# A change to a kernel

A Trainium2 kernel in raw Bass. Each change is traced through the code before it is run; then its result is given, and at the end why.

## The inputs

From the reference program:

~~~python
kernel_name = 'mk_adaln_d1_jaxref_r8_56bee1'
~~~

The reference program's inputs, by name, type and shape:

~~~text
L0_attn_x: float32 [1, 2048, 256]
L0_attn_q_w: float32 [256, 256]
L0_attn_k_w: float32 [256, 256]
L0_attn_v_w: float32 [256, 256]
L0_attn_g_w: float32 [256, 256]
L0_attn_out_w: float32 [256, 256]
L0_attn_fc1_w: float32 [256, 1024]
L0_attn_fc1_b: float32 [1024]
L0_attn_fc2_w: float32 [1024, 256]
L0_attn_fc2_b: float32 [256]
L0_attn_retn_norm_w: float32 [256]
L0_attn_final_norm_w: float32 [256]
L0_ffn_gate_w: float32 [16, 256]
L0_ffn_expert_gate_up: float32 [16, 352, 256]
L0_ffn_expert_down: float32 [16, 256, 176]
L0_ffn_shared_gate_up: float32 [1408, 256]
L0_ffn_shared_down: float32 [256, 704]
L0_ffn_shared_gate_vec: float32 [1, 256]
L0_c: float32 [1, 256]
L0_wmod: float32 [256, 1536]
~~~

## The kernel

This version passes the check below. Parts that the changes do not touch are left out, as marked.

~~~python
from contextlib import ExitStack
from dataclasses import dataclass
import numpy as np
import concourse.bass as bass
from concourse import mybir
F32 = mybir.dt.float32
F32R = mybir.dt.float32r
ALU = mybir.AluOpType
ACT = mybir.ActivationFunctionType
AX = mybir.AxisListType
P = 128
N = 2048
E = 256
KB = E // P
NT = N // P
H = 16
DH = E // H
PAIRS = H // 2
STRIP = 32
F = 1024
FB = F // P
NX = 16
NR = NX + 1
TOPK = 4
I = 176
IT = I - P
GU = 2 * I
SI = 704
SBLOCKS = 6
SFULL = SI // P
SREST = SI - SFULL * P
HROWS = P // 2
ETILES = N * TOPK // P + NX
EUSED = ETILES - 1
ROW = E + 4
SPARE = N * TOPK
REGION = N + P
EMPTY = NX * REGION
G = 512
NG = N // G
TPG = G // P
EARLY = NT - TPG - 2
RESULT_QUEUES = 4
# ... lines 44 to 47 left out
def shape_tables():
# ... lines 49 to 64 left out
    return {
        "t_trig": np.ascontiguousarray(trig.reshape(NT, P, 2, 2 * E)).astype(f32), "t_norm": tiled(norm),
        "t_causal": np.triu(np.ones((P, P), f32)), "t_smask": np.ascontiguousarray(state_mask).astype(f32),
        "t_parity": np.stack([1 - odd, odd], axis=1).astype(f32),
        "t_ident": np.eye(P, dtype=f32),
        "t_before": np.ascontiguousarray(np.broadcast_to(np.tril(np.ones((NX, NX), f32), -1)[None], (P, NX, NX))),
        "t_later": np.triu(np.ones((P, P), f32), 1),
        "t_route": np.concatenate([np.broadcast_to(np.concatenate([REGION * np.arange(NX, dtype=f32), P * np.arange(NX, dtype=f32),
# ... lines 73 to 82 stand in the diff
RING1 = 4
@dataclass
class Stage:
    sync: object
# ... lines 87 to 90 left out
    done: dict
# ... lines 92 to 101 left out
def build(nc, io, out):
    ctx = ExitStack()
    dram = {n: nc.dram_tensor(n, shape, F32, kind="Internal").ap() for n, shape in (
        ("dispatched", (EMPTY + RESULT_QUEUES * P, ROW)), ("results", (N * TOPK + (4 + NX) * P, E)), ("x3_rows", (N, E)), ("x4_rows", (N, E)))}
    with ctx:
        scopes = [ctx]
        home = {}
        def sb(name, shape, dt=F32, side="left"):
            size = 4 * int(np.prod(shape[1:]))
            tensor = scopes[-1].enter_context(nc.sbuf_tensor(name, shape, dt, side=side))
            home[name] = nc.sbuf_base - size if side == "left" else nc.sbuf_top
            return tensor
# ... lines 114 to 123 left out
        def wait(eng, s, value):
            if isinstance(value, int) and value <= 0:
                return
            eng.wait_ge(s, value)
        bank = [ctx.enter_context(nc.psum_tensor(f"bank{b}", [P, 512], F32)) for b in range(8)]
        ident = sb("ident", [P, P])
        neghalf, eps = sb("neghalf", [P, H]), sb("eps", [P, H])
        gb = sb("gb", [P, E])
# ... lines 132 to 134 left out
        s_filled = nc.alloc_semaphore("filled")
        s_down = nc.alloc_semaphore("down_in")
        late = ctx.enter_context(ExitStack())
        with ExitStack() as routed:
            with ExitStack() as attended:
# ... lines 140 to 145 left out
                place = [nc.sbuf_base + 31 & ~31]
# ... lines 147 to 149 left out
                def at(name, shape, dt=F32):
                    offset = place[0]
                    place[0] = offset + 4 * int(np.prod(shape[1:])) + 31 & ~31
                    return nc.alloc_sbuf_tensor_at(name, shape, dt, offset=offset)
# ... lines 154 to 157 left out
                rows = sb("rows", [P, NT, ROW], side="right")
# ... lines 159 to 161 left out
                logits = sb("logits", [P, NT, NR], side="right")
# ... lines 163 to 165 left out
                ebefore = sb("ebefore", [P, NX, NX], side="right")
# ... lines 167 to 195 left out
            place = [home["modb"]]
# ... lines 197 to 209 left out
            experts = experts_and_combine(nc, io, sem, wait, alone, bank, ident, gb, weights, tile_expert, tile_row, wgu, rows, dram,
# ... lines 211 to 232 left out
def attention(nc, io, sb, sem, wait, alone, bank, ident, neghalf, eps, modb, gb, h_all, x2T, wf1, wf2, wmod, w2_32):
# ... lines 234 to 257 left out
    hT = [sb(f"hT_{n}", [P, 2, KB, P], F32R) for n in ("hi", "lo")]
# ... lines 259 to 261 left out
    sg = sb("sg", [P, 2, E])
# ... lines 263 to 276 left out
    S = {n: sem("s_" + n) for n in names}
# ... lines 278 to 324 left out
        def load_table(dst, name, landed="tables"):
# ... lines 326 to 333 left out
        for table in TABLES:
# ... lines 335 to 543 left out
        def step(name, ins):
            count[name] = count.get(name, 0) + 1
            ins.then_inc(S[name], 1)
            dve.wait_ge(S[name], count[name])
# ... lines 548 to 737 left out
    def tensor(pe, mlp):
# ... lines 739 to 804 left out
        def project_qk(t, p):
            pe.wait_ge(S["hT_lo"], per(1, t))
            for k in range(KB):
                mm = product3(b_qk[:, :], [a[:, p, k, :] for a in hT], [w[:, k, 0:512] for w in wq], k == 0, k == KB - 1)
            mm.then_inc(S["qk_ps"], 1)
        def project_vg(t, p):
            wait(pe, S["m1"], per(1, t - 1))
            for k in range(KB):
                mm = product3(b_vg[:, :], [a[:, p, k, :] for a in hT], [w[:, k, 512:1024] for w in wq], k == 0, k == KB - 1)
            mm.then_inc(S["vg_ps"], 1)
        def attend(t, p):
            for pair in ((2, 1), (0, 3)):
                pe.wait_ge(S[f"m{pair[0]}"], per(1, t))
                pe.wait_ge(S[f"m{pair[1]}"], per(1, t))
                for c in range(KB):
                    for row in pair:
                        for e in range(2):
                            h = 8 * c + 2 * row + e
                            strip = STRIP * (h % 4)
                            mm = nc.tensor.matmul(b_o[strip:strip + STRIP, (h // 4) * P:(h // 4) * P + P], vpad[:, p, h, :],
# ... lines 825 to 831 left out
        def state_update(t, p):
            for a in range(2):
                mm = nc.tensor.matmul(b_st[:, a * 8 * (DH + 1):(a + 1) * 8 * (DH + 1)],
# ... lines 835 to 910 left out
def mlp(nc, io, sem, wait, alone, bank, ident, neghalf, modb, h_all, x2T, wf1, wf2, act1, a1, near, early, h3T,
        rows, logits, order, chosen, before_tile, ebefore, wsg, dram, s_filled, before):
    b1, b2, wr, xt, res, (st6, mv, ve, rstd), xn, hT32, fill, spare = near
    RING = RING1
# ... lines 915 to 921 left out
    S = {n: sem("m_" + n) for n in names}
# ... lines 923 to 933 left out
    def chunk(n):
        cols = slice(n * GU, n * GU + GU)
        return stage[:, n % 2, :, :], [w[:, :, cols] for w in wsg]
# ... lines 937 to 1020 left out
    def scalar(act):
        for g in range(1, NG):
            for b in range(FB):
                gelu(g, b)
                if g == 1 and b < SCH:
                    st, dst = chunk(b)
# ... lines 1027 to 1030 left out
    def split(g, b):
        dve, n = nc.vector, g * FB + b
        dve.wait_ge(S["a_hi"], n + 1)
        nc.vector.tensor_tensor(a1[1][:, b % RING, :], act1[:, b % 2, :], a1[0][:, b % RING, :].bitcast(F32), ALU.subtract).then_inc(S["a_lo"], 1)
    ahead.split = lambda b: split(0, b)
    def vector(dve):
# ... lines 1037 to 1039 left out
        for g in range(1, NG):
            for b in range(FB):
                if g == 1 and 0 < b <= SCH:
                    st, dst = chunk(b - 1)
                    dve.wait_ge(S["w_hi"], b)
                    nc.vector.tensor_tensor(dst[1], st, dst[0].bitcast(F32), ALU.subtract).then_inc(S["w_lo"], 1)
# ... lines 1046 to 1069 left out
    def first_product(g, b):
# ... lines 1071 to 1077 left out
        for k in range(KB):
            m = slice(b * P, b * P + P)
            for i, (wn, xn_) in enumerate(((0, 0), (0, 1), (1, 0))):
                mm = nc.tensor.matmul(hidden[b % 2][:, :], wf1[wn][:, k, m], x2T[xn_][:, k, cols],
                                      start=(k == 0 and i == 0), stop=(k == KB - 1 and i == 2))
        mm.then_inc(S["f_ps"], 1)
    def second_product(g, b):
# ... lines 1085 to 1094 left out
        for i in range(TPG):
            dst = outs[g % 2][i // 2][:, (i % 2) * E:(i % 2) * E + E]
            cols = slice(i * P, i * P + P)
            for j, (an, wn) in enumerate(((0, 0), (0, 1), (1, 0))):
                mm = nc.tensor.matmul(dst, a1[an][:, b % RING, cols], wf2[wn][:, b, :],
# ... lines 1100 to 1144 left out
def normalised_rows(nc, sem, wait, alone, neghalf, ident, modb, h_all, near, early, h3T, rows, logits, order, chosen, before_tile,
# ... lines 1146 to 1149 left out
    sp, pool, act, dve, pe = nc.sync, nc.gpsimd, nc.scalar, nc.vector, nc.tensor
    later = first > 0
    S = S if S else {n: sem("n_" + n) for n in ROW_STEPS}
# ... lines 1153 to 1228 left out
            nc.vector.tensor_tensor(before_tile[:, t + n + 1, :], before_tile[:, t + n, :], chosen[:, t + n, :], ALU.add).then_inc(S["before"], 1)
# ... lines 1230 to 1236 left out
    def route(g, i):
# ... lines 1238 to 1240 left out
        for k in range(KB):
            mm = nc.tensor.matmul(b_lg[:, 0:NR], hT32[:, p, k, :], wr[:, k, :], start=(k == 0), stop=(k == KB - 1))
        mm.then_inc(S["lg_ps"], 1)
    return Rows(S, store, inverse_std, evacuate, add_residual, stats, centre, modulate, low_part, keep_logits, compare, choose, transpose_h3, route)
def shared_and_dispatch(nc, io, sb, sem, wait, alone, bank, gb, weights, tile_expert, tile_row, h3T, rows, logits,
                        order, chosen, before_tile, ebefore, wsg, wgu, dram, s_filled, s_down, home, last):
    INT = mybir.dt.int32
    NB, LAST = SBLOCKS, SBLOCKS - 1
    HALF = NT // 2
    bank = [bank[n] for n in (0, 3, 5, 7, 1, 4, 2, 6)]
    LG = NG - 1
    RING, SKEW = 3, 2
    wsd = [sb(f"wsd_{n}", [P, NB, E], F32R) for n in ("hi", "lo")]
    hid = sb("hid", [P, 2, G])
    a1 = [sb(f"s_a1_{n}", [P, RING, G], F32R) for n in ("hi", "lo")]
    stage = sb("stage", [P, 2, 2, E])
    wsd_raw = nc.alloc_sbuf_tensor_at("wsd_raw", [P, NB, E], F32, offset=home["wsd_lo"])
    wda_raw = nc.alloc_sbuf_tensor_at("wda_raw", [P, NX, E], F32, offset=home["h3T_lo"])
    wda = [nc.alloc_sbuf_tensor_at(f"wda_{n}", [P, NX, E], F32R, offset=home[f"h3T_{n}"]) for n in ("hi", "lo")]
    x4, sh = sb("s_x4", [P, TPG, E]), sb("sh", [P, 2, E])
# ... lines 1261 to 1272 stand in the diff
    late_slots, slot32, ez = ebefore[:, EARLY:NT, :], weights, chosen
# ... lines 1274 to 1284 stand in the diff
    outs = [bank[4:6], bank[6:8]]
    NCHUNKS = 3
    x3_tiles = dram["x3_rows"].rearrange("(t p) e -> t p e", p=P)
    x4_tiles = dram["x4_rows"].rearrange("(t p) e -> t p e", p=P)
    def groups(body):
        for g in range(NG):
            body(g, g % 2)
    def chunk(n):
        b = 2 * n
        return (io["shared_d"][b * P:(b + 2) * P, :].rearrange("(b p) n -> p b n", p=P),
                wsd_raw[:, b:b + 2, :], [w[:, b:b + 2, :] for w in wsd])
    DOWN = NCHUNKS + NX
    PAIRED = [(e // 2) * 2 + (e % 2) * NX // 2 for e in range(NX // 2)]
    def pieces(g, b):
# ... lines 1299 to 1301 left out
    def piece(n):
        if n < DOWN:
            e = n - NCHUNKS
            return wgu[2][:, :, e, :], [w[:, :, e, :] for w in wgu[0:2]], S[f"gu_in{e // 4}"], 16 * 4
        d = n - DOWN
# ... lines 1307 to 1312 stand in the diff
            sp.dma_start(st, src).then_inc(S[f"down_in{n}"], 16)
        experts_gu = io["expert_gu"].rearrange("(k p) e n -> e p k n", p=P)
        def load_piece(n):
            st, _, landed, _ = piece(n)
            src = experts_gu[n - NCHUNKS, :, :, :] if n < DOWN else io["expert_d"][0:P, PAIRED[n - DOWN]:PAIRED[n - DOWN] + 2, :]
            sp.dma_start(st, src).then_inc(landed, 16)
        def load_x3(g, i):
            wait(sp, S[f"x4_out{i}"], g * 16)
            sp.dma_start(x4[:, i, :], x3_tiles[g * TPG + i, :, :]).then_inc(S[f"x_in{i}"], 16)
        def store_x4(g, i):
            sp.wait_ge(S["x4"], g * TPG + i + 1)
# ... lines 1324 to 1332 stand in the diff
                for d in (2 * g - 2, 2 * g - 1):
                    load_piece(DOWN + d)
                for n in range(TPG):
                    store_x4(g - 1, n)
            for i in range(TPG):
                load_x3(g, i)
            if g in (1, 2):
                if g == 1:
# ... lines 1341 to 1346 stand in the diff
                for i in range(TPG):
                    sp.wait_ge(last.S[f"row_out{i}"], 16)
                for e in range(NX):
# ... lines 1350 to 1363 stand in the diff
        for i in range(TPG):
            sp.wait_ge(S["x4"], NT - TPG + i + 1)
            sp.dma_start(x4_tiles[NT - TPG + i, :, :], x4[:, i, :]).then_inc(S[f"x4_out{i}"], 16)
    def gpsimd(pool):
        nc.gpsimd.memset(rows[:, :, E:ROW], 0.0).then_inc(S["pad"], 1)
        nc.gpsimd.memset(ones[:, :], 1.0).then_inc(S["ones"], 1)
        pool.wait_ge(S["pad"], 1)
        pool.wait_ge(s_filled, 16)
        def low_down(n):
            _, st, dst = chunk(n)
            pool.wait_ge(S["w_hi"], n + 1)
            nc.gpsimd.tensor_tensor(dst[1], st, dst[0].bitcast(F32), ALU.subtract).then_inc(S["wd_lo"], 1)
        PACE = 4
        sent = [0]
        def number(k, tiles):
            for t in tiles:
                wait(pool, s_sent[t], 16 * k)
            cols = slice(tiles[0], tiles[-1] + 1)
            nc.gpsimd.tensor_copy(rows[:, cols, E:E + 1].bitcast(INT), dest[:, k, cols].unsqueeze(2)).then_inc(S["col"], 1)
        def send(k, tiles, numbered, ready):
            pool.wait_ge(S["col"], numbered)
            pool.wait_ge(S["slots"], ready)
            for t in tiles:
                if sent[0] % PACE == 0:
                    pool.wait_ge(S["g_ps"], sent[0] // PACE + 1)
                sent[0] += 1
                pool.indirect_dma_start(out=dram["dispatched"], out_offset=bass.IndirectOffsetOnAxis(ap=slot[:, k, t:t + 1], axis=0),
                                        in_=rows[:, t, :], in_offset=None).then_inc(s_sent[t], 16)
        near, far = range(0, EARLY // 2), range(EARLY // 2, EARLY)
# ... lines 1393 to 1399 stand in the diff
        last.inverse_std(LG, 2)
        last.inverse_std(LG, 3)
        low_down(1)
# ... lines 1403 to 1405 left out
        for k in range(1, TOPK):
# ... lines 1407 to 1412 left out
        done = 2 * TOPK
# ... lines 1414 to 1424 left out
    def scalar(act, experts):
        def split(st, dst, landed, count):
            act.wait_ge(landed, count)
            nc.scalar.copy(dst[0], st).then_inc(S["w_hi"], 1)
# ... lines 1429 to 1432 left out
        def high_down(n):
            _, st, dst = chunk(n)
# ... lines 1435 to 1458 left out
        def body(g, q):
            for b in range(3 if g == 0 else 0, NB):
                silu(g, b)
                if g == LG and b == LAST:
                    experts.high_x(0)
                high(g, b)
                if g == 0 and b == NB - 1:
                    exponentials()
                for n in pieces(g, b):
# ... lines 1468 to 1473 stand in the diff
        dve.wait_ge(S["fc2"], per(NB, g))
        wait(dve, S["x4"], per(1, t - 2))
        nc.vector.scalar_tensor_tensor(sh[:, p, :], outs[q][i // 2][:, (i % 2) * E:(i % 2) * E + E], sgate[:, bass.ds(t, 1)],
                                       gb[:, :], ALU.mult, ALU.mult).then_inc(S["sh"], 1)
    def add_last(i):
# ... lines 1479 to 1481 left out
        nc.gpsimd.tensor_tensor(x4[:, i, :], sh[:, p, :], x4[:, i, :], ALU.add).then_inc(S["x4"], 1)
    def scale_last(i):
        scale_shared(LG, i, LG % 2)
    def vector(dve, experts):
        def low(st, dst, n):
            dve.wait_ge(S["w_hi"], n + 1)
            nc.vector.tensor_tensor(dst[1], st, dst[0].bitcast(F32), ALU.subtract).then_inc(S["w_lo"], 1)
        done = [0]
        def chain(ins):
            done[0] += 1
            ins.then_inc(S["chain"], 1)
            dve.wait_ge(S["chain"], done[0])
        def flat(x):
            return x[:, :, :].rearrange("p t e -> p (t e)")
        def ascending(lo, hi):
            span = slice(lo * NX, hi * NX)
# ... lines 1498 to 1504 stand in the diff
            dve.wait_ge(S["first"], 1)
            ascending(0, EARLY)
        def rank_late():
            ascending(EARLY, NT)
            dve.wait_ge(S["rank_ps"], 2)
            ranked = b_rank[:, 0:(NT - EARLY) * NX].rearrange("p (t e) -> p t e", e=NX)
            chain(nc.vector.tensor_tensor(late_slots, ranked, region.unsqueeze(1).broadcast_to([P, NT - EARLY, NX]), ALU.add))
        def slots(k, late):
            tiles = slice(EARLY, NT) if late else slice(0, EARLY)
# ... lines 1514 to 1516 left out
            nc.vector.tensor_copy(slot[:, k, tiles], slot32[:, k, tiles]).then_inc(S["slots"], 1)
        def tiles_begun():
            dve.wait_ge(S["count_ps"], 1)
            nc.vector.tensor_tensor(first_free[:, :], b_count[0:1, NX:2 * NX], region[0:1, :], ALU.add).then_inc(S["free"], 1)
# ... lines 1521 to 1524 left out
            nc.vector.tensor_copy(lane[:, :, 0], lane_expert.broadcast_to([P, 2])).then_inc(S["marks"], 1)
            nc.vector.tensor_scalar(lane[:, :, 1], begun[:, 0:2], float(P), lane_row, ALU.mult, ALU.add).then_inc(S["marks"], 1)
# ... lines 1527 to 1531 left out
                nc.vector.tensor_scalar(marks[:, c, :], tile_no, position[:, c:c + 1], starts[:, c:c + 1], ALU.is_equal, ALU.mult).then_inc(S["marks"], 1)
        def experts_of_tiles():
            dve.wait_ge(S["tiles_ps"], 1)
            nc.vector.tensor_scalar(tile_expert[0:1, :], b_count[0:1, 0:ETILES], NX - 1.0, None, ALU.min).then_inc(S["tiles"], 1)
            chain(nc.vector.scalar_tensor_tensor(which[:, :], b_count[0:1, ETILES:2 * ETILES], 0.0, empty_row, ALU.is_ge, ALU.mult))
            nc.vector.scalar_tensor_tensor(tile_row[0:1, :], b_count[0:1, ETILES:2 * ETILES], float(EMPTY), which[:, :], ALU.add, ALU.add).then_inc(S["tiles"], 1)
        def less_best():
            chain(nc.vector.tensor_reduce(best[:, :], logits[:, :, 0:NX], AX.X, ALU.max))
            nc.vector.tensor_tensor(ez[:, :, :], logits[:, :, 0:NX], best[:, :].unsqueeze(2).broadcast_to([P, NT, NX]), ALU.subtract).then_inc(S["ez"], 1)
# ... lines 1541 to 1550 left out
            nc.vector.tensor_tensor(weights[:, :, :], weights[:, :, :], wrec[:, :].unsqueeze(1).broadcast_to([P, TOPK, NT]), ALU.mult).then_inc(S["weighed"], 1)
# ... lines 1552 to 1556 left out
                nc.vector.tensor_tensor(hid[:, b % 2, :], hid[:, b % 2, :], up_b[b % 2][:, :], ALU.mult).then_inc(S["hid"], 1)
            else:
                nc.vector.tensor_tensor(hid[0:HROWS, b % 2, :], hid[HROWS:P, b % 2, :], gate_b[b % 2][HROWS:P, :], ALU.mult).then_inc(S["hid"], 1)
# ... lines 1560 to 1573 left out
            nc.vector.tensor_tensor(x4[:, i, :], sh[:, p, :], x4[:, i, :], ALU.add).then_inc(S["x4"], 1)
# ... lines 1575 to 1635 left out
        def body(g, q):
            if g == 0:
                first_blocks()
            for b in range(3 if g == 0 else 0, NB):
# ... lines 1640 to 1643 left out
                if g == LG and b == LAST:
                    experts.low_x(0)
                low_hidden(g, b)
                route(g, b)
# ... lines 1648 to 1653 stand in the diff
            width = len(tiles) * NX
            cols = slice(tiles[0], tiles[-1] + 1)
            nc.tensor.matmul(b_rank[:, 0:width], ones[:, :], before_tile[:, cols, :], start=True, stop=False)
# ... lines 1657 to 1663 stand in the diff
            for c, t in enumerate((0, HALF, 1, HALF + 1)):
                nc.tensor.matmul(b_count[:, c:c + 1], before_tile[:, t:t + HALF, :], ones[:, 0:1], start=True, stop=True)
            nc.tensor.matmul(b_count[0:1, NX:2 * NX], ones[:, 0:1], before_tile[:, NT, :], start=True, stop=True).then_inc(S["count_ps"], 1)
            ranks(range(EARLY, NT))
        def starts_before():
            pe.wait_ge(S["starts"], 1)
            pe.wait_ge(S["free"], 1)
            nc.tensor.matmul(b_count[:, 4:6], later[:, :], starts[:, :], start=True, stop=False, skip_group_check=True)
            nc.tensor.matmul(b_count[:, 5:6], ones[:, :], starts[:, 0:1], start=False, stop=True, skip_group_check=True).then_inc(S["base_ps"], 1)
        def tiles_in_order():
            pe.wait_ge(S["marks"], 4)
            for n in range(2):
                for c in range(2):
                    mm = nc.tensor.matmul(b_count[0:1, n * ETILES:(n + 1) * ETILES], lane[:, c, n:n + 1], marks[:, c, :], start=(c == 0), stop=(c == 1))
            mm.then_inc(S["tiles_ps"], 1)
        def first_product(g, b):
            n = g * NB + b
            cols = bass.ds(g * G, G)
            for part, dst, done in ((0, gate_b, "g_ps"), (SFULL * P, up_b, "u_ps")):
# ... lines 1683 to 1686 left out
                for k in range(KB):
                    for i, (wn, xn_) in enumerate(((0, 0), (0, 1), (1, 0))):
                        mm = nc.tensor.matmul(dst[b % 2][:, :], wsg[wn][:, k, start:start + P], h3T[xn_][:, k, cols],
                                              start=(k == 0 and i == 0), stop=(k == KB - 1 and i == 2))
                mm.then_inc(S[done], 1)
        def second_product(g, b, q):
# ... lines 1693 to 1701 left out
                    pe.wait_ge(S["tiles"], 2)
            for i in range(TPG):
                dst = outs[q][i // 2][:, (i % 2) * E:(i % 2) * E + E]
                for an, wn in ((0, 0), (0, 1), (1, 0)) if b < LAST else ((0, 0), (0, 1)):
                    mm = nc.tensor.matmul(dst, a1[an][:, b % RING, i * P:i * P + P], wsd[wn][:, b, :],
# ... lines 1707 to 1729 left out
        starts_before()
        def body(g, q):
            for b in range(NB if g else 0):
# ... lines 1733 to 1749 stand in the diff
    bank = [bank[n] for n in (0, 3, 5, 7, 1, 4, 2, 6)]
    XR, YR = 16, RESULT_QUEUES
    TROWS = P // 2
    place = [0]
    def at(name, shape, dt=F32):
        offset = place[0] + 31 & ~31
        place[0] = offset + 4 * int(np.prod(shape[1:]))
        return nc.alloc_sbuf_tensor_at(name, shape, dt, offset=offset)
    wda = before["wda"]
    FIRST = 4
    place[0] = home["table"]
    xe = [at(f"xe{r}", [P, ROW]) for r in range(FIRST - 1)]
    assert place[0] <= home["counted"]
    xe.append(nc.alloc_sbuf_tensor_at("xe_first", [P, ROW], F32, offset=home["logits"]))
# ... lines 1764 to 1785 stand in the diff
    res_tiles = dram["results"][0:N * TOPK, :].rearrange("(t p k) e -> t p k e", k=TOPK, p=P)
# ... lines 1787 to 1799 stand in the diff
        return (j - r % YR) * (16 // YR) + 16
    def t_count(t, c):
        return (t - c) * (16 // CR) + 16
    def token_tile(step, first):
        return (step - first) // FRESH if step >= first and (step - first) % FRESH == 0 else None
# ... lines 1805 to 1814 stand in the diff
        for t in range(STEPS):
            body(t, t % XR, lambda lag, t=t: 0 <= t - lag < EUSED)
    LOADED, SUMMED, GATED, ADDED, STORED = WHOLE + XR, WHOLE + 10, WHOLE + 15, WHOLE + 16, WHOLE + 18
    LATE = NT - CR
    def results_sent(eng, t):
        for i in range(YR):
            last = t * FRESH + WHOLE - 1 - i
            eng.wait_ge(s_sent[last % YR], sent(last, last))
    def sync(sp):
        sp.wait_ge(before["tiles"], 2)
        sp.wait_ge(before["weighed"], 1)
        def load_results(t, c):
            wait(sp, s_total, t - CR + 1)
            sp.dma_start(x4t[:, c, :], x4_tiles[t, :, :]).then_inc(s_x4[c], 16)
            results_sent(sp, t)
            if t < NT - 1:
                sp.dma_start(ys[:, c, :, :], res_tiles[t, :, :, :]).then_inc(s_ys[c], 16)
# ... lines 1832 to 1840 stand in the diff
                row = sp.value_load(tile_row[0:1, bass.ds(j, 1)], min_val=0, max_val=EMPTY + (YR - 1) * P)
                sp.dma_start(xe[r][:, 0:E + 1], dispatched[bass.ds(row, P), 0:E + 1]).then_inc(s_in[r], 16)
            if j == 7:
                before["store_last"](sp)
# ... lines 1845 to 1852 stand in the diff
        pipeline(body)
        for t in range(token_tiles(LOADED), NT):
            load_results(t, t % CR)
    def gpsimd(pool):
        pool.wait_ge(before["weighed"], 1)
# ... lines 1858 to 1869 stand in the diff
            pool.indirect_dma_start(out=dram["results"], out_offset=bass.IndirectOffsetOnAxis(ap=xe[r][:, E:E + 1].bitcast(INT), axis=0),
                                    in_=yb[:, r % YR, :], in_offset=None).then_inc(s_sent[r % YR], 16)
        def apply_gate(t, c):
            pool.wait_ge(s_sum, per(TOPK, t))
            nc.gpsimd.tensor_tensor(ys[:, c, 0, :], ys[:, c, 0, :], gb[:, :], ALU.mult).then_inc(s_gated, 1)
        def add_rest(t, c):
# ... lines 1876 to 1878 left out
            nc.gpsimd.tensor_tensor(total[:, c, :], ys[:, c, 0, :], x4t[:, c, :], ALU.add).then_inc(s_total, 1)
# ... lines 1880 to 1894 left out
        for r in range(YR):
            pool.wait_ge(s_sent[r], sent_in_all(r))
    def high_x(j, p):
        act = nc.scalar
        act.wait_ge(S["xT_ps"], per(1, j))
        wait(act, S["gu_ps"], per(1, j - 2))
        nc.scalar.copy(xT[0][:, p, :, :], t_bank[p][:, 0:E]).then_inc(S["x_hi"], 1)
    def low_x(j, p):
        dve = nc.vector
        dve.wait_ge(S["x_hi"], per(1, j))
        nc.vector.tensor_tensor(xT[1][:, p, :, :].rearrange("p k s -> p (k s)"), t_bank[p][:, 0:E],
# ... lines 1906 to 1918 stand in the diff
            nc.scalar.activation(sg[:, p, :], gu_bank[p][:, 0:I], ACT.Silu).then_inc(S["sg"], 1)
        def high_h(j, p, q):
            act.wait_ge(S["hT_ps"], per(1, j))
            wait(act, S["y_ps"], per(1, j - 4))
            nc.scalar.copy(hT[0][:, q, :], hT_bank[p][:, 0:2 * P]).then_inc(S["h_hi"], 1)
        def result(j, r):
            act.wait_ge(S["y_ps"], per(1, j))
            wait(act, s_sent[r % YR], sent(j - YR, r))
            nc.scalar.copy(yb[:, r % YR, :], y_bank[r % 2][:, 0:E]).then_inc(S["y"], 1)
# ... lines 1928 to 1930 left out
        def body(j, r, live):
            if live(0) and j > 0: high_x(j, r % 2)
            if live(1): silu(j - 1, (r - 1) % 2)
# ... lines 1934 to 1941 stand in the diff
        pipeline(body)
        for t in range(token_tiles(STORED), NT):
            if t == NT - 2:
                act.wait_ge(s_total, NT - CR)
                results_sent(act, NT - 1)
                act.dma_start(ys[:, (NT - 1) % CR, 2:TOPK, :], res_tiles[NT - 1, :, 2:TOPK, :]).then_inc(s_half, 16)
            store(t, t % CR)
# ... lines 1949 to 1958 stand in the diff
            dve.wait_ge(S["sg"], per(1, j))
            wait(dve, S["hT_ps"], per(1, j - 2))
            nc.vector.tensor_tensor(hx[:, p, 0:P], sg[:, p, 0:P], gu_bank[p][:, I:I + P], ALU.mult)
            twice = hx[:, p, P:2 * P].rearrange("p (n c) -> p n c", n=2)[:, :, 0:IT]
            nc.vector.tensor_tensor(twice, sg[:, p, P:I].unsqueeze(1).broadcast_to([P, 2, IT]),
                                    gu_bank[p][:, I + P:GU].unsqueeze(1).broadcast_to([P, 2, IT]), ALU.mult).then_inc(S["hx"], 1)
        def low_h(j, p, q):
            dve.wait_ge(S["h_hi"], per(1, j))
            nc.vector.tensor_tensor(hT[1][:, q, :], hT_bank[p][:, 0:2 * P], hT[0][:, q, :].bitcast(F32), ALU.subtract).then_inc(S["h_lo"], 1)
        def combine(t, c, k):
# ... lines 1969 to 1975 left out
            nc.vector.scalar_tensor_tensor(ys[:, c, 0, :], ys[:, c, k, :], weights[:, k, bass.ds(t, 1)], ys[:, c, 0, :], ALU.mult, ALU.add).then_inc(s_sum, 1)
        def finish(t, c):
            dve.wait_ge(s_sum, per(TOPK, t))
            dve.wait_ge(s_gated, t)
            dve.wait_ge(s_total, t)
            nc.vector.tensor_tensor(ys[:, c, 0, :], ys[:, c, 0, :], gb[:, :], ALU.mult).then_inc(s_gated, 1)
# ... lines 1982 to 1984 left out
            nc.vector.tensor_tensor(total[:, c, :], ys[:, c, 0, :], x4t[:, c, :], ALU.add).then_inc(s_total, 1)
        def body(j, r, live):
            if live(0) and j > 0: low_x(j, r % 2)
            if live(1): product(j - 1, (r - 1) % 2)
            if live(2): low_h(j - 2, r % 2, (r - 2) % 4)
# ... lines 1990 to 1997 stand in the diff
                    combine(t, t % CR, k)
                    if k == TOPK - 1 and t >= LATE:
                        finish(t, t % CR)
        pipeline(body)
        for t in range(NT):
            for k in range(TOPK):
                if t >= token_tiles(SUMMED + k):
                    combine(t, t % CR, k)
                    if k == TOPK - 1 and t >= LATE:
                        finish(t, t % CR)
    pe = nc.tensor
    def transpose_x(j, r):
        if j == 0:
            pe.wait_ge(before["tiles"], 2)
# ... lines 2012 to 2024 left out
    def gate_up(j, p, e):
        pe.wait_ge(S["x_lo"], per(1, j))
        wait(pe, S["hx"], per(1, j - 2))
        for k in range(KB):
            for i, (xn_, wn) in enumerate(((0, 0), (0, 1), (1, 0))):
                mm = nc.tensor.matmul(gu_bank[p][:, 0:GU], xT[xn_][:, p, k, :], wgu[wn][:, k, e, :],
                                      start=(k == 0 and i == 0), stop=(k == KB - 1 and i == 2))
        mm.then_inc(S["gu_ps"], 1)
    def transpose_h(j, p):
        if j == 0:
            pe.wait_ge(before["sh"], NT - TPG)
        pe.wait_ge(S["hx"], per(1, j))
        wait(pe, S["h_lo"], per(1, j - 2))
        for k in range(2):
            tr = nc.tensor.transpose(hT_bank[p][:, k * P:k * P + P], hx[:, p, k * P:k * P + P], ident[:, :])
        tr.then_inc(S["hT_ps"], 1)
    def down(j, r, e):
        p = r % 2
        pe.wait_ge(S["h_lo"], per(1, j))
        wait(pe, S["y"], per(1, j - 2))
# ... lines 2045 to 2059 stand in the diff
            if n == 0:
                down(f, f % XR, expert(f % XR))
        if live(2): transpose_h(j - 2, r % 2)
        for f in finished(j)[1:]:
            down(f, f % XR, expert(f % XR))
    def one_step(t):
# ... lines 2066 to 2072 stand in the diff
        'L0_attn_fc1_b', 'L0_attn_fc2_w', 'L0_attn_fc2_b', 'L0_attn_retn_norm_w', 'L0_attn_final_norm_w', 'L0_c', 'L0_wmod']
def kernel(**inputs):
    import concourse.bacc as _bacc
    from concourse.bass_utils import run_bass_kernel_spmd as _run
# ... lines 2077 to 2080 left out
    arrays["qkvg"] = np.ascontiguousarray(np.concatenate([inputs[f"L0_attn_{w}_w"] for w in "qkvg"], axis=1))
# ... lines 2082 to 2093 left out
    io = {n: nc.dram_tensor(n, a.shape, mybir.dt.from_np(a.dtype), kind="ExternalInput").ap() for n, a in arrays.items()}
# ... lines 2095 to 2098 left out
~~~

## The check

Each version is built for the chip and then run in the instruction-level simulator with its race detector on. The run must end, and the outputs must be finite and agree with the reference within bounds. A version can fail by a data race, a semaphore race, a deadlock, NaN or inf, wrong values, a read of memory that it has not written, or a refusal by the build. The simulator fills memory that was never written with NaN and refuses most reads of bytes that still belong to an earlier tile.

## Change 1, to the kernel above

~~~diff
--- before.py
+++ after.py
@@ -73,10 +73,10 @@
                                                                    np.arange(ETILES, dtype=f32), np.arange(NT * NX) % NX > 0]).astype(f32)[None],
                                                    (P, 2 * NX + ETILES + NT * NX)),
                                    np.stack([s % NX, REGION * (s % NX) - EMPTY], axis=1).astype(f32),
-                                   np.broadcast_to((P * (np.arange(ETILES) % RESULT_QUEUES)).astype(f32)[None], (P, ETILES))], axis=1),
+                                   np.broadcast_to((P * (np.arange(ETILES) % RESULT_QUEUES)).astype(f32)[None], (P, ETILES)),
+                                   (SPARE + (4 + np.arange(NX))[None, :] * P + s[:, None]).astype(np.int32).view(f32)], axis=1),
         "t_dest": ((np.arange(NT)[None, None, :] * P + s[:, None, None]) * TOPK + np.arange(TOPK)[None, :, None]).astype(np.int32),
         "t_spare": (SPARE + np.arange(4)[None, :] * P + s[:, None]).astype(np.int32),
-        "t_unfilled": (SPARE + (4 + np.arange(NX))[None, :] * P + s[:, None]).astype(np.int32),
     }
 def per(count, t):
     return t * count + count
@@ -1261,12 +1261,13 @@
     sgate = sb("sgate", [P, NT])
     later, ones = sh[:, 0, 0:P], sh[:, 0, P:2 * P]
     ROUTE = 2 * NX + ETILES + NT * NX
-    table = sb("table", [P, ROUTE + 2 + ETILES])
+    UNFILLED = ROUTE + 2 + ETILES
+    table = sb("table", [P, UNFILLED + NX])
     empty_row = table[0:1, ROUTE + 2:ROUTE + 2 + ETILES]
     lane_expert, lane_row = table[:, ROUTE:ROUTE + 1], table[:, ROUTE + 1:ROUTE + 2]
     same_row = table[:, 2 * NX + ETILES:2 * NX + ETILES + NT * NX]
     region, steps, tile_no = table[:, 0:NX], table[:, NX:2 * NX], table[:, 2 * NX:2 * NX + ETILES]
-    dest, unfilled = sb("dest", [P, TOPK, NT], INT), sb("unfilled", [P, NX], INT)
+    dest = sb("dest", [P, TOPK, NT], INT)
     best = sb("best", [P, NT])
     pick, slot = sb("pick", [P, NT, NX]), sb("slot", [P, TOPK, NT], INT)
     early_slots = nc.alloc_sbuf_tensor_at("early_slots", [P, EARLY, NX], F32, offset=home["fill"])
@@ -1274,11 +1275,14 @@
     counted, begun, starts, position, lane = sb("counted", [P, 4]), sb("begun", [P, 4]), sb("starts", [P, 2]), sb("position", [P, 2]), sb("lane", [P, 2, 2])
     above = pick[:, 0:4, :]
     which = pick[0:1, 0:ETILES // NX, :].rearrange("p t e -> p (t e)")
+    hold = nc.alloc_sbuf_tensor_at("hold", [P, 2, 2, E], F32R, offset=home["ebefore"])
+    wdt = nc.alloc_sbuf_tensor_at("wdt", [P, NX, ROW], F32R, offset=home["rows"])
+    UNITS, SOON = NX // 2, EARLY // 2
     marks = sh[:, 1, 0:2 * ETILES].rearrange("p (c n) -> p c n", n=ETILES)
     first_free = sb("first_free", [1, NX], INT)
     wsum, wrec = sb("wsum", [P, NT]), sb("wrec", [P, NT])
     names = """tab_in ones down_in0 down_in1 down_in2 gu_in0 gu_in1 gu_in2 gu_in3 wd_in0 wd_in1 wd_in2 wd_in3 w_hi wd_lo w_lo z_ps g_ps u_ps act hid a_hi a_lo fc2 x_in0 x_in1 x_in2 x_in3 sh x4 x4_out0 x4_out1 x4_out2 x4_out3
-        chain ez exps rank_ps count_ps base_ps tiles_ps first slots pad col tiles free starts marks weighed""".split()
+        chain ez exps rank_ps count_ps base_ps tiles_ps first slots pad col tiles free starts marks weighed rest_in rest_hi rest_top rest_lo""".split()
     S = {n: sem("r_" + n) for n in names}
     s_sent = [sem(f"r_sent{t}") for t in range(NT)]
     gate_b, up_b, b_rank, b_count = bank[0:2], bank[2:4], bank[6], bank[7]
@@ -1307,6 +1311,25 @@
         e = PAIRED[d]
         return (wda_raw[:, e:e + 2, :] if d < NX // 2 - 2 else stage[:, d % 2, :, :], [w[:, e:e + 2, :] for w in wda],
                 S[f"wd_in{d // 2}"], 16 * 2)
+    def split_rest(u):
+        act, pair = nc.scalar, slice(2 * u, 2 * u + 2)
+        if u == 0:
+            act.wait_ge(S["weighed"], 1)
+            act.wait_ge(s_down, 16)
+        if u == SOON:
+            act.wait_ge(S["rest_in"], 16)
+        wait(act, S["rest_lo"], u - 1)
+        nc.scalar.copy(hold[HROWS:P, u % 2, :, :], rows[HROWS:P, pair, 0:E]).then_inc(S["rest_hi"], 1)
+        nc.scalar.copy(wdt[0:HROWS, pair, 0:E], rows[0:HROWS, pair, 0:E]).then_inc(S["rest_top"], 1)
+    def low_rest(u):
+        dve, pair = nc.vector, slice(2 * u, 2 * u + 2)
+        dve.wait_ge(S["rest_hi"], u + 1)
+        nc.vector.tensor_tensor(wdt[HROWS:P, pair, 0:E], rows[HROWS:P, pair, 0:E], hold[HROWS:P, u % 2, :, :].bitcast(F32),
+                                ALU.subtract).then_inc(S["rest_lo"], 1)
+    def load_rest(sp):
+        sp.dma_start(rows[:, EARLY:NX, 0:E], io["expert_rest"][:, EARLY:NX, :]).then_inc(S["rest_in"], 16)
+    def rest_units(g, b):
+        return {2: (0,), 3: (1,), 4: (2,), 5: (3, 4)}.get(b, ()) if g == LG else ()
     def sync(sp):
         def load_down(n):
             src, st, _ = chunk(n)
@@ -1324,9 +1347,7 @@
             sp.dma_start(x4_tiles[g * TPG + i, :, :], x4[:, i, :]).then_inc(S[f"x4_out{i}"], 16)
         def fill_up(e):
             row = sp.value_load(first_free[0:1, e:e + 1], min_val=0, max_val=EMPTY)
-            sp.dma_start(dram["dispatched"][bass.ds(row, P), 0:E], gb[:, :]).then_inc(s_filled, 16)
-            with nc.allow_non_contiguous_dma(reason="one index per row"):
-                sp.dma_start(dram["dispatched"][bass.ds(row, P), E:E + 1].bitcast(INT), unfilled[:, e:e + 1]).then_inc(s_filled, 16)
+            sp.dma_start(dram["dispatched"][bass.ds(row, P), 0:E + 1], table[:, UNFILLED + e - E:UNFILLED + e + 1]).then_inc(s_filled, 16)
         def body(g, q):
             if g:
                 sp.wait_ge(S["g_ps"], NB * g)
@@ -1341,6 +1362,10 @@
                     sp.wait_ge(S["free"], 1)
                 for e in range(NX // 2 * (g - 1), NX // 2 * g):
                     fill_up(e)
+            if g == 2:
+                for t in range(EARLY):
+                    sp.wait_ge(s_sent[t], 16 * TOPK)
+                sp.dma_start(rows[:, 0:EARLY, 0:E], io["expert_rest"][:, 0:EARLY, :]).then_inc(s_down, 16)
             if g == 0:
                 sp.wait_ge(S["slots"], TOPK)
                 sp.wait_ge(last.S["x3_out"], 16 * TPG)
@@ -1350,14 +1375,14 @@
                     load_piece(NCHUNKS + e)
                 for d in (NX // 2 - 2, NX // 2 - 1):
                     load_piece(DOWN + d)
-        for dst, name in ((later, "t_later"), (table, "t_route"), (dest, "t_dest"), (unfilled, "t_unfilled")):
+        for dst, name in ((later, "t_later"), (table, "t_route"), (dest, "t_dest")):
             sp.dma_start(dst[tuple([slice(None)] * len(dst.shape))], io[name]).then_inc(S["tab_in"], 16)
         for n in range(NCHUNKS):
             load_down(n)
         for i in range(TPG):
             last.store(NT - TPG + i, i)
         groups(body)
-        sp.wait_ge(s_filled, 16 * (1 + 2 * NX))
+        sp.wait_ge(s_filled, 16 * (1 + NX))
         for t in range(NT):
             sp.wait_ge(s_sent[t], 16 * TOPK)
     def store_last(sp):
@@ -1393,7 +1418,7 @@
         near2, far2 = range(EARLY, EARLY + 3), range(EARLY + 3, NT)
         last.inverse_std(LG, 0)
         last.inverse_std(LG, 1)
-        pool.wait_ge(S["tab_in"], 64)
+        pool.wait_ge(S["tab_in"], 48)
         number(0, near)
         number(0, far)
         low_down(0)
@@ -1468,6 +1493,8 @@
                     if n >= DOWN + NX // 2 - 2:
                         act.wait_ge(S["g_ps"], NB * NG)
                     split(*piece(n))
+                for u in rest_units(g, b):
+                    split_rest(u)
         groups(body)
     def scale_shared(g, i, q):
         dve, t, p = nc.vector, g * TPG + i, i % 2
@@ -1498,7 +1525,7 @@
             chain(nc.vector.tensor_tensor_scan(flat(order)[:, span], same_row[:, span], flat(chosen)[:, span], 0.0, ALU.mult, ALU.add))
             chain(nc.vector.tensor_tensor(order[:, lo:hi, :], order[:, lo:hi, :], chosen[:, lo:hi, :], ALU.mult))
         def rank_early():
-            dve.wait_ge(S["tab_in"], 64)
+            dve.wait_ge(S["tab_in"], 48)
             dve.wait_ge(S["rank_ps"], 1)
             ranked = b_rank[:, 0:EARLY * NX].rearrange("p (t e) -> p t e", e=NX)
             nc.vector.tensor_tensor(early_slots[:, :, :], ranked, region.unsqueeze(1).broadcast_to([P, EARLY, NX]), ALU.add).then_inc(S["first"], 1)
@@ -1648,6 +1675,8 @@
                 for n in pieces(g, b):
                     st, dst, _, _ = piece(n)
                     low(st, dst, n)
+                for u in rest_units(g, b):
+                    low_rest(u)
         groups(body)
     def tensor(pe, experts):
         def ranks(tiles):
@@ -1657,7 +1686,7 @@
             nc.tensor.matmul(b_rank[:, 0:width], later[:, :], chosen[:, cols, :], start=False, stop=True).then_inc(S["rank_ps"], 1)
         def early_ranks():
             pe.wait_ge(S["ones"], 1)
-            pe.wait_ge(S["tab_in"], 64)
+            pe.wait_ge(S["tab_in"], 48)
             ranks(range(EARLY))
         def count():
             pe.wait_ge(last.S["before"], 2 + TPG)
@@ -1733,17 +1762,16 @@
                 first_product(g, b)
                 if g == 1 and b == 0:
                     tiles_in_order()
-                if g == LG and b == LAST:
-                    experts.step(0)
                 if b >= SKEW:
                     second_product(g, b - SKEW, q)
                 else:
                     second_product(g - 1, NB - SKEW + b, 1 - q)
         groups(body)
         second_product(LG, LAST - 1, LG % 2)
-        experts.step(1)
+        experts.step(0)
         second_product(LG, LAST, LG % 2)
-    done = dict(S, store_last=store_last, wda=wda, pieces=NX + NX // 2, scale_last=scale_last, add_last=add_last)
+    done = dict(S, store_last=store_last, wda=wda, pieces=NX + NX // 2, scale_last=scale_last, add_last=add_last, wdt=wdt,
+                split_rest=split_rest, low_rest=low_rest, load_rest=load_rest, soon=SOON, units=UNITS)
     return Stage(sync, gpsimd, scalar, vector, tensor, done)
 def experts_and_combine(nc, io, sem, wait, alone, bank, ident, gb, weights, tile_expert, tile_row, wgu, rows, dram, s_down, out, home, before):
     INT = mybir.dt.int32
@@ -1764,22 +1792,20 @@
     place[0] = home["wsg_lo"]
     xe += [at(f"xe{r}", [P, ROW]) for r in range(FIRST, XR)]
     xT = [at(f"xT_{n}", [P, 2, KB, P], F32R) for n in ("hi", "lo")]
-    place[0] = home["hid"]
-    wdt = at("wdt", [P, NX, E], F32R)
-    place[0] = home["ebefore"]
     sg, hx = at("e_sg", [P, 2, I]), at("hx", [P, 2, 2 * P])
-    assert place[0] <= home["logits"]
+    assert place[0] <= home["ebefore"]
+    wdt = before["wdt"]
     place[0] = home["wsd_hi"]
     hT = [at(f"e_hT_{n}", [P, 4, 2 * P], F32R) for n in ("hi", "lo")]
     yb = at("yb", [P, YR, E])
-    names = "w_hi w_lo w_lo2 zero xT_ps x_hi x_lo gu_ps sg hx hT_ps h_hi h_lo y_ps y".split()
+    names = "zero xT_ps x_hi x_lo gu_ps sg hx hT_ps h_hi h_lo y_ps y".split()
     S = {n: sem("e_" + n) for n in names}
     s_in = [sem(f"e_in{r}") for r in range(XR)]
     s_sent = [sem(f"e_sent{r}") for r in range(YR)]
     CR = 4
     s_ys, s_x4, s_out = [[sem(f"c_{n}{c}") for c in range(CR)] for n in ("ys", "x4", "out")]
     s_sum, s_gated, s_total, s_half = sem("c_sum"), sem("c_gated"), sem("c_total"), sem("c_half")
-    ys = nc.alloc_sbuf_tensor_at("ys", [P, CR, TOPK, E], F32, offset=home["rows"])
+    ys = nc.alloc_sbuf_tensor_at("ys", [P, CR, TOPK, E], F32, offset=home["hid"])
     x4t = nc.alloc_sbuf_tensor_at("x4t", [P, CR, E], F32, offset=home["stage"])
     total = nc.alloc_sbuf_tensor_at("total", [P, CR, E], F32, offset=home["s_x4"])
     x4_tiles = dram["x4_rows"].rearrange("(t p) e -> t p e", p=P)
@@ -1787,13 +1813,8 @@
     out_tiles = out.rearrange("a (t p) e -> (a t) p e", p=P)
     t_bank, gu_bank, hT_bank, y_bank = bank[0:2], bank[2:4], bank[4:6], bank[6:8]
     dispatched = dram["dispatched"]
-    NCH = 4
     LAG = 4
-    EASY = 3
     ahead = Ahead()
-    def chunk(n):
-        c = slice(4 * n, 4 * n + 4)
-        return rows[:, c, 0:E], wdt[:, c, :]
     def sent_in_all(r):
         return (EUSED - r + YR - 1) // YR * 16
     def sent(j, r):
@@ -1805,10 +1826,8 @@
     def token_tiles(first):
         return (STEPS - 1 - first) // FRESH + 1
     def finished(step):
-        if step <= LAG + 1:
-            return [0, 1] if step == LAG + 1 else []
         if step < EUSED - 1:
-            return [step - LAG]
+            return [step - LAG] if step >= LAG else []
         return [EUSED - 1 - LAG, EUSED - LAG] if step == EUSED - 1 else [step - LAG + 1]
     STEPS = EUSED + LAG - 1
     def pipeline(body):
@@ -1832,9 +1851,8 @@
             else:
                 sp.dma_start(ys[:, c, 0:2, :], res_tiles[t, :, 0:2, :]).then_inc(s_ys[c], 16)
         def body(j, r, live):
-            if j == 2:
-                sp.dma_start(rows[:, :, 0:E], io["expert_rest"]).then_inc(s_down, 16)
             if j == FIRST:
+                before["load_rest"](sp)
                 sp.wait_ge(before["g_ps"], SBLOCKS * NG)
             if live(0):
                 wait(sp, s_sent[r % YR], sent(j - XR, r))
@@ -1845,8 +1863,6 @@
             if j == LOADED - 1:
                 for i in range(TPG):
                     sp.wait_ge(before[f"x4_out{i}"], 16 * NG)
-                sp.wait_ge(S["w_lo"], EASY)
-                sp.wait_ge(S["w_lo2"], NCH - EASY)
             t = token_tile(j, LOADED)
             if t is not None:
                 load_results(t, t % CR)
@@ -1858,12 +1874,6 @@
         nc.gpsimd.memset(hx[:, :, :], 0.0).then_inc(S["zero"], 1)
         for i in range(TPG):
             before["add_last"](i)
-        pool.wait_ge(before["x4"], NT)
-        for n in range(EASY, NCH):
-            pool.wait_ge(S["w_hi"], n + 1)
-            st, dst = chunk(n)
-            nc.gpsimd.tensor_tensor(dst[TROWS:P], st[TROWS:P], dst[TROWS:P].bitcast(F32), ALU.subtract).then_inc(S["w_lo2"], 1)
-        pool.wait_ge(S["w_lo2"], NCH - EASY)
         def send(j, r):
             pool.wait_ge(S["y"], per(1, j))
             alone(pool)
@@ -1906,13 +1916,6 @@
                                 xT[0][:, p, :, :].bitcast(F32).rearrange("p k s -> p (k s)"), ALU.subtract).then_inc(S["x_lo"], 1)
     ahead.high_x, ahead.low_x = lambda j: high_x(j, j % 2), lambda j: low_x(j, j % 2)
     def scalar(act):
-        def high_w(n):
-            if n == 0:
-                act.wait_ge(s_down, 16)
-                act.wait_ge(before["fc2"], SBLOCKS * NG)
-            st, dst = chunk(n)
-            nc.scalar.copy(dst, st).then_inc(S["w_hi"], 1)
-        act.wait_ge(before["weighed"], 1)
         def silu(j, p):
             act.wait_ge(S["gu_ps"], per(1, j))
             wait(act, S["hx"], per(1, j - 2))
@@ -1934,8 +1937,9 @@
             if live(2): high_h(j - 2, r % 2, (r - 2) % 4)
             for f in finished(j):
                 result(f, f % XR)
-            if 1 <= j <= NCH:
-                high_w(j - 1)
+            u = before["soon"] + j - 1
+            if j >= 1 and u < before["units"]:
+                before["split_rest"](u)
             t = token_tile(j, STORED)
             if t is not None:
                 store(t, t % CR)
@@ -1949,10 +1953,6 @@
         for c in range(CR):
             act.wait_ge(s_out[c], 16 * (NT // CR))
     def vector(dve):
-        def low_w(n):
-            dve.wait_ge(S["w_hi"], n + 1)
-            st, dst = chunk(n)
-            nc.vector.tensor_tensor(dst[TROWS:P], st[TROWS:P], dst[TROWS:P].bitcast(F32), ALU.subtract).then_inc(S["w_lo"], 1)
         def product(j, p):
             if j == 0:
                 dve.wait_ge(S["zero"], 1)
@@ -1990,8 +1990,9 @@
             if 1 <= j <= 2:
                 before["scale_last"](2 * j - 2)
                 before["scale_last"](2 * j - 1)
-            if 2 <= j < 2 + EASY:
-                low_w(j - 2)
+            u = before["soon"] + j - 1
+            if j >= 1 and u < before["units"]:
+                before["low_rest"](u)
             for k in range(TOPK):
                 t = token_tile(j, SUMMED + k)
                 if t is not None:
@@ -2045,15 +2046,15 @@
         for i, (hn, wn) in enumerate(((0, 0), (0, 1), (1, 0))):
             nc.tensor.matmul(y_bank[p][:, 0:E], hT[hn][:, r % 4, 0:P], wda[wn][:, e, :], start=(i == 0), stop=False)
         for hn in range(2):
-            mm = nc.tensor.matmul(y_bank[p][:, 0:E], hT[hn][:, r % 4, P:2 * P], wdt[:, e, :], start=False, stop=(hn == 1))
+            mm = nc.tensor.matmul(y_bank[p][:, 0:E], hT[hn][:, r % 4, P:2 * P], wdt[:, e, 0:E], start=False, stop=(hn == 1))
         mm.then_inc(S["y_ps"], 1)
     def step(j, r, live):
         if live(0): load_expert(j, r)
         if live(0): transpose_x(j, r)
         if live(1): gate_up(j - 1, (r - 1) % 2, expert((r - 1) % XR))
-        if j == LAG + 1:
-            pe.wait_ge(S["w_lo"], EASY)
-            pe.wait_ge(S["w_lo2"], NCH - EASY)
+        if j == LAG:
+            pe.wait_ge(before["rest_lo"], before["units"])
+            pe.wait_ge(before["rest_top"], before["units"])
             pe.wait_ge(before["w_lo"], before["pieces"])
             pe.wait_ge(before["sh"], NT)
         for n, f in enumerate(finished(j)):
@@ -2066,7 +2067,7 @@
         step(t, t % XR, lambda lag: 0 <= t - lag < EUSED)
     ahead.step = one_step
     def tensor(pe):
-        for t in range(2, STEPS):
+        for t in range(1, STEPS):
             one_step(t)
     return Stage(sync, gpsimd, scalar, vector, tensor, S, ahead)
 _INS = ['L0_attn_x', 'L0_attn_out_w', 'L0_attn_fc1_w',
~~~

### Trace

1. Hunks in order.
- `t_route` gains NX int columns viewed as f32; `t_unfilled` goes.
- `table` widens to UNFILLED + NX; `unfilled` tensor goes.
- New `hold` at home["ebefore"], `wdt` at home["rows"]; semaphores rest_in, rest_hi, rest_top, rest_lo.
- New `split_rest`, `low_rest`, `load_rest`, `rest_units`.
- `fill_up` becomes one DMA from `table`.
- SP at g == 2 waits for early sends and loads `rows[:, 0:EARLY, 0:E]`, incrementing s_down.
- tab_in waits 64 become 48; the s_filled wait becomes 16 * (1 + NX).
- ACT and DVE bodies call the rest units in the last group.
- `experts.step(0)` moves after `second_product(LG, LAST - 1)`; `step(1)` goes to the expert stage.
- `sg`, `hx` follow `xT` in the wsg_lo chain; `ys` moves to home["hid"].
- NCH/EASY, `high_w`, `low_w`, w_hi/w_lo/w_lo2 and the Pool subtraction go; `finished` changes; PE waits at j == LAG; the tensor loop starts at 1.

2. Table widths. ETILES = 64 + 16 = 80, ROUTE = 32 + 80 + 256 = 368, UNFILLED = 450, width 466. The concatenation gives 368 + 2 + 80 + 16 = 466. For e = 0, `table[:, UNFILLED + e - E:UNFILLED + e + 1]` is 194:451, 257 columns; for e = 15 it is 209:466. All are inside and written by the table DMA. The last column carries index bits. The other 256 columns are finite filler whose results go to spare rows. Values reach about 3.5e4, and a gate-up product of them stays far below the fp32 limit.

3. tab_in now has three DMAs, 48, with waits of 48 on Pool, DVE and PE. s_filled: the one initial fill is 16 and sixteen fill_ups are 256; 16 * 17 = 272 agrees. Could xe0..2 overwrite `table` while a fill reads it? `sp.wait_ge(s_filled, 16 * (1 + NX))` ends the shared SP program before the expert loads. Space: `table` grows 64 bytes, `unfilled` frees 64.

4. Early load of rows. EARLY = 10, SOON = 5, UNITS = 8. SP waits `s_sent[t] >= 64` for t in 0..9, so all four sends of each tile have completed. Can this deadlock? Sends are paced by `pool.wait_ge(S["g_ps"], sent[0] // PACE + 1)`; 64 sends need at most 60 // 4 + 1 = 16, met in group 2, block 3. SP has already issued the group 2 loads by then, so PE reaches 16 without the group 3 work of SP. No cycle is visible.

5. Split in place. Unit u covers slots 2u, 2u+1. ACT rounds the lower half into `hold[u % 2]`, then rounds the upper half in place through `wdt`. DVE waits rest_hi >= u + 1 and writes source minus hold. Reuse of hold: `wait(act, S["rest_lo"], u - 1)`; for u = 2 the value 1 says unit 0 is done, for u = 7 it is 6, unit 5. Units 0..4 use s_down, 5..7 use rest_in, issued by SP at j = 4 after its final waits on every s_sent. ACT calls j = 1, 2, 3 give u = 5, 6, 7; DVE the same. PE at j = 4 waits rest_lo >= 8 and rest_top >= 8. These close.

6. `hold` is 4096 bytes from home["ebefore"]. Its contents are routing scratch, and split_rest(0) waits "weighed". The late slots are consumed before the weights, since `slot32` is `weights`, and ez is consumed in computing the weights. The lines that allocate what lies up to `logits` are left out; `ebefore` itself is 1024, and three tensors of the sizes used (1024, 1024, 1088) would give 4160, enough. The DVE line that computes weighed sits in left-out lines, so its block number is not known.

7. Moved step. ACT at (3,5) does silu, then high_x(0), which waits xT_ps, then high. PE does second_product(3,4) before step(0); that needs the a1 parts of block 4, made in the preceding ACT and DVE trip. second_product(3,5) comes after step(0). No cycle. `finished`: step 4 gives [0], 5 gives [1], step 78 gives [74, 75], consistent with LAG = 4.

8. ys: 4 * 4 * 256 * 4 = 16384 bytes at hid; hid 4096 plus two s_a1 of 6144 is 16384, so `stage` is reached exactly and not entered. Its first write waits for sent results, long after the last second_product.

9. sg and hx. In the old code they began at home["ebefore"], over routing scratch, and the assert bounded them by logits. Now they follow xT. From home["wsg_lo"]: twelve xe of 1040, aligned to 1056, take 12672; xT takes 4096, reaching 16768; sg 1408, reaching 18176; hx 2048, reaching 20224. The new assert `place[0] <= home["ebefore"]` requires this range to lie below ebefore. One wsg part is KB * 2 * SI * 4 = 2 * 1408 * 4 = 11264 bytes, so two are 22528. With hi allocated before lo on the right side, hx falls at 6912..8960 of wsg_hi: row k = 1 begins at 5632, so columns 320..831 of it. The allocation lines are left out, but the loader treats the chain as shared weights: SP waits `before["g_ps"], SBLOCKS * NG` before loading xe4 onward there.

10. Who writes hx first, and after what? Pool: `pool.wait_ge(before["weighed"], 1)`, then `nc.gpsimd.memset(hx[:, :, :], 0.0)`. Those are adjacent lines. The old address needed exactly that wait, since order, chosen and ebefore die at weighed. The new address needs PE to have finished those reads of `wsg[wn][:, k, start:start + P]` that overlap hx; all reads of wsg are over at (3,5), g_ps = 24.

11. Does Pool know g_ps = 24 some other way? Its sends give g_ps >= 16 at most, which is group 2, block 3. weighed is a DVE routing result and ACT now waits for it at (3,2), so it must come before the end of the PE products. `add_last` comes after the memset. The removed `pool.wait_ge(before["x4"], NT)` was also after it. Lines 1414 to 1424, the tail of the shared Pool program, are left out; the printed lines show no such wait. The Trainium skill's overview page says the engines run in parallel and synchronise only through semaphores, with unsynchronised access to the same memory a real hazard.

12. sg and xT for comparison: sg is written by ACT after gu_ps(0), and xT after xT_ps, both of which follow the last first_product in PE program order. DVE's writes of hx come after sg. Only the memset is early.

13. Weighing: counts, table columns, rest splitting and step order hold. The fault is the hx memset, ordered after weighed but not after the last reads of the shared gate and up weights. The race detector should report Pool's write against PE's reads; should it land early, shared values would also be wrong, but the race is met first. The remaining doubt is the left-out allocation and Pool tail. Forecast: a data race.

Verdict before the run: it fails with a data race (chance of passing: 20 in 100).

### Result

The version failed with a data race.

~~~text
RaceCondition: Single-core race (core 0)
WRITE(hx_5330) without proper synchronization with prior op READ(wsg_hi) which is PE instruction #2176, but this WRITE is only synchronized with PE instructions through #2105.
Prior Instruction I-10837 :  PE Matmult out=[dt.float32@bank5_set:[[512, 128], [1, 512]]] in=[dt.float32r@h3T_lo_set+3584:[[4096, 128], [1, 512]], dt.float32r@wsg_hi_set+2048:[[2816, 128], [1, 128]]] start_tensor_calc=False stop_tensor_calc=False tile_size=(128, 128) tile_position=(0, 0) 
Current Instruction I-7339 :  PL Memset wait:S[r_weighed]>=1 out=[dt.float32@hx_5330_set:[[512, 128], [1, 512]]] mode=Const constant=0  update:S[e_zero]++1
~~~

## Trying a fix

Steps 10 and 11 found it: `hx_5330` is the Pool memset behind `r_weighed`. PE #2176 reads `wsg_hi` elements 2048 to 2175, inside the range of step 9; Pool's waits cover #2105 only. Pool needs `g_ps` at `SBLOCKS * NG` before the memset, as SP takes.

~~~diff
--- before.py
+++ after.py
@@ -1872,4 +1872,5 @@
     def gpsimd(pool):
         pool.wait_ge(before["weighed"], 1)
+        pool.wait_ge(before["g_ps"], SBLOCKS * NG)
         nc.gpsimd.memset(hx[:, :, :], 0.0).then_inc(S["zero"], 1)
         for i in range(TPG):
~~~

Count 24 on `g_ps` follows every shared-weight read that overlaps `hx`, so the memset is ordered behind them. Pool's paced sends precede this wait and PE needs only those, so no cycle appears; `zero` is needed first by the expert product. `sg` and `xT` are already ordered through expert PE steps. A second race around `hold` or `ys` could still show, since neighbouring allocations are left out, but their printed waits look complete. Chance of passing: 84 in 100.

The patched version passed the check.

The run confirms that the detector no longer reports the race and that the outputs agree; the patched version was not run on a chip. The patch cures the fault and gives up only the overlap of the memset with the last products. In the forecast, "PE needs only those" is false: `early_ranks` also waits for `S["ones"]`, from a Pool memset that precedes the wait. That all sends precede it rests on left-out lines 1414 to 1424.

## Why change 1 failed

The first write to reused memory must be ordered after the last access, here a read, by its former users. The rule comes from the code and the message; the overview page of the Trainium skill, which step 11 names, supports it.

Before the change, `hx` lay on routing scratch, so "weighed" was the matching wait and protected the same memset.

On a chip an early memset could zero shared-expert weights still to be read, giving wrong values depending on timing (not run).

The trace in hindsight. The forecast was right, and steps 9 to 11 decided it. One sentence is false: step 6 puts the DVE line that computes weighed in left-out lines, but the instruction that ends in `.then_inc(S["weighed"], 1)` is printed. Only the place it is called from, and so its block number, is left out. The forecast does not rest on that.

Step 9 rested on a left-out allocation order and step 11 on the left-out tail of the shared Pool program. The failing run settles both: the new `hx` does overlap the weights, and no hidden wait covers the reported read. Step 6 also used left-out sizes for `hold`. The patched version keeps that layout and passes in the simulator. Step 13 named no second fault, and the run of the patched version showed none.

To carry over. When a buffer moves onto memory with a different last reader, check the first write on every engine, including an initial memset, and ask whether its existing wait covers the new region's readers rather than the old one's.
